# Value projection of head pairs 2 and 3 moved from plain fp32 matmuls to three-part float32r products, with the operand splitting on ScalarE, VectorE and GpSimd

A Trainium2 kernel in raw Bass, reviewed for correctness before it was run.

## The reference

~~~python
import numpy as np
import jax
import jax.numpy as jnp
def _softmax(x, axis=-1):
    return jax.nn.softmax(x, axis=axis)
def _gelu(x):
    return jax.nn.gelu(x, approximate=True)
def _silu(x):
    return jax.nn.silu(x)
def _sigmoid(x):
    return jax.nn.sigmoid(x)
def _layernorm(x, axis=-1, eps=1e-05):
    m = jnp.mean(x, axis=axis, keepdims=True)
    v = jnp.var(x, axis=axis, keepdims=True)
    return (x - m) / jnp.sqrt(v + eps)
def _scatter_add(tgt, idx, src, axis=0):
    return tgt.at[idx].add(src)
def _segment_sum(src, seg, n):
    return jax.ops.segment_sum(src, seg, n)
kernel_name = 'mk_flamingo_gated_d1_seqx_r4_1e13eb'
def setup_inputs(seed: int=0):
    np.random.seed(seed)
    _w = jnp.asarray
    def _rec_inputs():
        import jax
        import jax.numpy as jnp
        _rk = jax.random.key(seed)
        x = -0.0002928 + 1 * jax.random.normal(jax.random.fold_in(_rk, 1), (2, 1024, 256), jnp.float32)
        _lenS = 1024 - jax.random.randint(jax.random.fold_in(_rk, 7), (2,), 0, max(1, 1024 // 4) + 1, jnp.int32)
        _lenS2 = 77 - jax.random.randint(jax.random.fold_in(_rk, 8), (2,), 0, max(1, 77 // 4) + 1, jnp.int32)
        _ctx_1024P = jax.random.normal(jax.random.fold_in(_rk, 11), (2, 16, 256), jnp.float32)
        _ctx_1024c = jax.random.dirichlet(jax.random.fold_in(_rk, 511), 0.3 * jnp.ones((16,), jnp.float32), (2, 77))
        _ctx_1024t = jnp.einsum('bsk,bkd->bsd', _ctx_1024c, _ctx_1024P)
        _ctx_1024t = _ctx_1024t * jax.lax.rsqrt(jnp.mean(jnp.square(_ctx_1024t)) + 1e-12) * 0.953939
        ctx_1024 = -1.52775e-05 + 0.999936 * (_ctx_1024t + 0.3 * jax.random.normal(jax.random.fold_in(_rk, 611), (2, 77, 256), jnp.float32))
        _g = jax.random.normal(jax.random.fold_in(_rk, 9001), (2, 1), jnp.float32)
        _g = jnp.sign(_g) * jnp.maximum(jnp.abs(_g), 1.0) + (_g == 0) * 1.0
        g_xattn = _g[0]
        g_ffn = _g[1]
        return (x, ctx_1024, g_xattn, g_ffn)
    x, ctx_1024, g_xattn, g_ffn = _rec_inputs()
    def _L0_xattn_setup():
        import jax, jax.numpy as jnp
        import numpy as np
        DIM = 256
        NUM_HEADS = 8
        HEAD_DIM = 64
        INNER = NUM_HEADS * HEAD_DIM
        key = jax.random.key(seed)
        ks = jax.random.split(key, 7)
        B, N, M = (8, 128, 1024)
        x = jax.random.normal(ks[0], (B, N, DIM), dtype=jnp.float32)
        context = jax.random.normal(ks[1], (B, M, DIM), dtype=jnp.float32)
        s_in = 1.0 / np.sqrt(DIM)
        s_inner = 1.0 / np.sqrt(INNER)
        Wq = jax.random.normal(ks[2], (DIM, INNER), dtype=jnp.float32) * s_in
        Wk = jax.random.normal(ks[3], (DIM, INNER), dtype=jnp.float32) * s_in
        Wv = jax.random.normal(ks[4], (DIM, INNER), dtype=jnp.float32) * s_in
        Wo = jax.random.normal(ks[5], (INNER, DIM), dtype=jnp.float32) * s_inner
        bo = jax.random.normal(ks[6], (DIM,), dtype=jnp.float32) * 0.01
        return {'x': x, 'context': context, 'Wq': Wq, 'Wk': Wk, 'Wv': Wv, 'Wo': Wo, 'bo': bo}
    _L0_xattn_all = _L0_xattn_setup()
    _L0_xattn_in = {k: v for k, v in _L0_xattn_all.items() if k in ('Wq', 'Wk', 'Wv', 'Wo', 'bo')}
    del _L0_xattn_all
    def _L0_ffn_setup():
        import jax, jax.numpy as jnp
        import numpy as np
        def fixed_quant(x, width, frac_width):
            scale = jnp.float32(2.0 ** frac_width)
            imax = jnp.float32(2 ** (width - 1) - 1)
            imin = jnp.float32(-2 ** (width - 1))
            return jnp.clip(jnp.round(x * scale), imin, imax) / scale
        IN_F, HID_F, OUT_F = (256, 1024, 256)
        B, S = (4, 512)
        ACT_Q = (8, 4)
        W_Q = (8, 6)
        BIAS_Q = (8, 6)
        def quantized_linear(x, w, b):
            xq = fixed_quant(x, *ACT_Q)
            wq = fixed_quant(w, *W_Q)
            bq = fixed_quant(b, *BIAS_Q)
            return jnp.einsum('bsi,oi->bso', xq, wq) + bq
        def quantized_relu(x):
            return jax.nn.relu(fixed_quant(x, *ACT_Q))
        key = jax.random.key(seed)
        k_x, k_w1, k_b1, k_w2, k_b2 = jax.random.split(key, 5)
        x = jax.random.normal(k_x, (B, S, IN_F), dtype=jnp.float32)
        w1 = jax.random.normal(k_w1, (HID_F, IN_F), dtype=jnp.float32) / np.sqrt(IN_F)
        b1 = jax.random.normal(k_b1, (HID_F,), dtype=jnp.float32) / np.sqrt(IN_F)
        w2 = jax.random.normal(k_w2, (OUT_F, HID_F), dtype=jnp.float32) / np.sqrt(HID_F)
        b2 = jax.random.normal(k_b2, (OUT_F,), dtype=jnp.float32) / np.sqrt(HID_F)
        return {'x': x, 'w1': w1, 'b1': b1, 'w2': w2, 'b2': b2}
    _L0_ffn_all = _L0_ffn_setup()
    _L0_ffn_in = {k: v for k, v in _L0_ffn_all.items() if k in ('w1', 'b1', 'w2', 'b2')}
    del _L0_ffn_all
    return {'x': x, 'ctx_1024': ctx_1024, 'g_xattn': g_xattn, 'g_ffn': g_ffn, 'L0_xattn_Wq': _L0_xattn_in['Wq'], 'L0_xattn_Wk': _L0_xattn_in['Wk'], 'L0_xattn_Wv': _L0_xattn_in['Wv'], 'L0_xattn_Wo': _L0_xattn_in['Wo'], 'L0_xattn_bo': _L0_xattn_in['bo'], 'L0_ffn_w1': _L0_ffn_in['w1'], 'L0_ffn_b1': _L0_ffn_in['b1'], 'L0_ffn_w2': _L0_ffn_in['w2'], 'L0_ffn_b2': _L0_ffn_in['b2']}
def reference(x, ctx_1024, g_xattn, g_ffn, L0_xattn_Wq, L0_xattn_Wk, L0_xattn_Wv, L0_xattn_Wo, L0_xattn_bo, L0_ffn_w1, L0_ffn_b1, L0_ffn_w2, L0_ffn_b2):
    import jax
    import jax.numpy as jnp
    def _L0_xattn_ref(x, context, Wq, Wk, Wv, Wo, bo):
        import jax, jax.numpy as jnp
        import numpy as np
        DIM = 256
        NUM_HEADS = 8
        HEAD_DIM = 64
        INNER = NUM_HEADS * HEAD_DIM
        B, N, _ = x.shape
        M = context.shape[1]
        scale = HEAD_DIM ** (-0.5)
        q = (x @ Wq).reshape(B, N, NUM_HEADS, HEAD_DIM).transpose(0, 2, 1, 3)
        k = (context @ Wk).reshape(B, M, NUM_HEADS, HEAD_DIM).transpose(0, 2, 1, 3)
        v = (context @ Wv).reshape(B, M, NUM_HEADS, HEAD_DIM).transpose(0, 2, 1, 3)
        attn = jax.nn.softmax(jnp.einsum('bhnd,bhmd->bhnm', q, k) * scale, axis=-1)
        out = jnp.einsum('bhnm,bhmd->bhnd', attn, v)
        out = out.transpose(0, 2, 1, 3).reshape(B, N, INNER)
        return out @ Wo + bo
    def _L0_ffn_ref(x, w1, b1, w2, b2):
        import jax, jax.numpy as jnp
        import numpy as np
        def fixed_quant(x, width, frac_width):
            scale = jnp.float32(2.0 ** frac_width)
            imax = jnp.float32(2 ** (width - 1) - 1)
            imin = jnp.float32(-2 ** (width - 1))
            return jnp.clip(jnp.round(x * scale), imin, imax) / scale
        IN_F, HID_F, OUT_F = (256, 1024, 256)
        B, S = (4, 512)
        ACT_Q = (8, 4)
        W_Q = (8, 6)
        BIAS_Q = (8, 6)
        def quantized_linear(x, w, b):
            xq = fixed_quant(x, *ACT_Q)
            wq = fixed_quant(w, *W_Q)
            bq = fixed_quant(b, *BIAS_Q)
            return jnp.einsum('bsi,oi->bso', xq, wq) + bq
        def quantized_relu(x):
            return jax.nn.relu(fixed_quant(x, *ACT_Q))
        h = quantized_linear(x, w1, b1)
        h = quantized_relu(h)
        out = quantized_linear(h, w2, b2)
        return out
    x = x + jnp.tanh(g_xattn[0]) * _L0_xattn_ref(_layernorm(x, axis=-1), ctx_1024, L0_xattn_Wq, L0_xattn_Wk, L0_xattn_Wv, L0_xattn_Wo, L0_xattn_bo)
    x = x + jnp.tanh(g_ffn[0]) * _L0_ffn_ref(_layernorm(x, axis=-1), L0_ffn_w1, L0_ffn_b1, L0_ffn_w2, L0_ffn_b2)
    return x
_drawn_inputs = setup_inputs
def setup_inputs(seed=0):
    import zlib
    import numpy as np
    out = dict(_drawn_inputs(seed))
    spreads = {}
    factors = {'L0_xattn_bo': 4.159}
    for name, (base, spread) in spreads.items():
        noise = np.random.default_rng([zlib.crc32(name.encode()), seed]).standard_normal(out[name].shape)
        drawn = base * np.exp(spread * noise) if base else spread * noise
        out[name] = jnp.asarray(drawn.astype(out[name].dtype))
    for name, factor in factors.items():
        out[name] = (out[name] * factor).astype(out[name].dtype)
    return out
~~~

## The kernel before

This version passed the check below.

Parts that the change does not touch are left out, as marked.

~~~python
from contextlib import ExitStack
import concourse.bass as bass
from concourse import mybir
ALU = mybir.AluOpType
ACT = mybir.ActivationFunctionType
AX = mybir.AxisListType
F32 = mybir.dt.float32
BF16 = mybir.dt.bfloat16
F32R = mybir.dt.float32r
I8 = mybir.dt.int8
P = 128
B, N, D = 2, 1024, 256
M = 77
H, HD = 8, 64
INNER = H * HD
F = 1024
DK = D // P
PAIRS = H // 2
HALF = H // 2 * M
HM = H * M
MP = 2 * M
MW = 80
HMP = H * MW
MC = HMP // P
FC = F // P
TB = N // P
TILES = B * TB
TP = TILES // 2
SCALE = float(HD) ** -0.5
EPS = 1e-5
AQ, WQ = 16.0, 64.0
WARM = 7
FIRST_OF = tuple(range(0, TILES, 2))
BIAS_IN = {TILES - 5: (TILES - 9, TILES - 8), TILES - 4: (TILES - 7, TILES - 6), TILES - 3: (TILES - 5, TILES - 4),
           TILES - 2: (TILES - 3,), TILES - 1: (TILES - 2,)}
K_LAST = TILES - 4
HEAD0 = 1
WIN = 32
FLANK = WIN // 2
WINDOWS = HMP // 2 // WIN
EVEN = ((0, 0), (1, 0), (2, 0), (3, 1)), ((4, 1), (5, 2), (2, 1), (7, 2)), ((8, 3), (9, 3), (6, 2), (7, 3))
ODD = ((2, 0), (3, 1), (0, 0), (1, 0)), ((2, 1), (7, 2), (4, 1), (5, 2)), ((6, 2), (7, 3), (8, 3), (9, 3))
assert HEAD0 + M <= MW and HMP % P == 0 and 2 * MW == 5 * WIN and P == 4 * WIN
PARTS = ((0, 0), (0, 1), (1, 0))
LOW_FROM_PSUM = (3,)
LOW_FIRST = ((0, 0), (1, 0), (0, 1))
def flamingo_kernel(nc, x, ctx_in, g_xattn, g_ffn, wq, wk, wv, wo, bo, w1, b1, w2, b2, out):
    x_v = x.rearrange("b (j p t) d -> p b j t d", p=P, t=2)
    out_v = out.rearrange("b (j p t) d -> p b j t d", p=P, t=2)
    with ExitStack() as stack:
        def sb(name, shape, dt=F32):
            return stack.enter_context(nc.sbuf_tensor(name, shape, dt))
        def ps(name, shape):
            return stack.enter_context(nc.psum_tensor(name, shape, F32))
        def sem(name):
            return stack.enter_context(nc.semaphore(name))
        def words_of(name, shape):
            with nc.sbuf_tensor(name + "_words", shape, F32R) as words:
# ... lines 59 to 61 left out
        ctx_sb = sb("ctx_sb", [M, B, D])
        wq_words, wq_sb = words_of("wq_sb", [P, DK, INNER])
        wk_sb = sb("wk_sb", [P, DK, INNER])
        wv_sb = sb("wv_sb", [P, DK, INNER])
        wo_sb = sb("wo_sb", [P, PAIRS, D])
        w1_sb = sb("w1_sb", [P, FC, D])
        w2_sb = sb("w2_sb", [P, DK, F])
        bo_sb = sb("bo_sb", [1, D])
        bo_parts = sb("bo_parts", [1, 2, D], F32R)
        g_sb = sb("g_sb", [P, 2])
        b1_sb = sb("b1_sb", [P, FC])
        b2_sb = sb("b2_sb", [P, D])
        ident = sb("ident", [P, P])
        ident_r = sb("ident_r", [P, P], F32R)
        ident_b = sb("ident_b", [P, P], BF16)
        minus_ident = sb("minus_ident", [P, P], F32R)
        mhalf = sb("mhalf", [P, 4])
        ctxT = sb("ctxT", [P, DK, MP])
        wqT = sb("wqT", [P, PAIRS, D])
        kT = sb("kT", [P, PAIRS, MP])
        vz = sb("vz", [P, B, PAIRS, FLANK + MW + FLANK])
        a_sb = sb("a_sb", [P, 2, B, DK, HM], F32R)
        u_sb = sb("u_sb", [P, 2, B * MC, D], F32R)
        a1_whole = sb("a1_whole", [P, DK, HM])
        u_whole = sb("u_whole", [P, 2, 2 * D])
        w1q = sb("w1q", [P, FC, D], I8)
        w2q = sb("w2q", [P, DK, F], I8)
        w1T = sb("w1T", [P, DK, F], BF16)
        w2T = sb("w2T", [P, FC, D], BF16)
        b1q = sb("b1q", [P, FC], I8)
        b1z = sb("b1z", [P, FC])
        b2q = sb("b2q", [P, D], I8)
        b2_gated = sb("b2_gated", [P, D])
        tg = sb("tg", [P, 2])
        st1 = sb("st1", [P, TILES, 6])
        mv1 = sb("mv1", [P, TILES, 2])
        ve1 = sb("ve1", [P, TILES])
# ... lines 99 to 130 left out
        OWN_BANK = {3: h_ps[:, 1, 0:D], 4: h_ps[:, 0, 0:D]}
# ... lines 132 to 146 left out
        a_banks = {(0, 0): of_ps, (1, 0): sc_ps, (0, 1): tr_banks, (1, 1): h_ps}
        def a_psum_of(c, half, b):
            return a_banks[c, half][:, :, 0:2 * MP].rearrange("p q (j b m) -> p q j b m", j=2, b=B)[:, :, :, b, :]
        def a_part(a, half):
            return a.rearrange("p (q j m) -> p q j m", q=2, m=M)[:, :, 2 * half:2 * half + 2, :]
        a_units = ((0, 0), (1, 0), (0, 1), (1, 1))
        def u_of(b, n, part):
            first, end = ((0, 2), (3, 5), (2, 3))[n]
            return u_sb[:, part, MC * b + first:MC * b + end, :].rearrange("p c n -> p (c n)")
        u_banks = {(0, 0): h_ps[:, 0, :], (0, 1): h_ps[:, 1, :], (0, 2): ffn_ps,
                   (1, 0): h_ps[:, 0, :], (1, 1): h_ps[:, 1, :], (1, 2): ffn_ps}
        x_in = [sem(f"x_in{j}") for j in range(5)]
        ctx_in_sb = sem("ctx_in_sb")
        wk_in = [sem(f"wk_in{c}") for c in range(DK)]
        wq_in, wv_in, wo_in, w1_in, w2_in = (sem(n) for n in (
            "wq_in", "wv_in", "wo_in", "w1_in", "w2_in"))
        g_in, bo_in, b1_in, b2_in = sem("g_in"), sem("bo_in"), sem("b1_in"), sem("b2_in")
        zeroed, ident_set, consts, vz_zero, pad_set = (sem(n) for n in (
            "zeroed", "ident_set", "consts", "vz_zero", "pad_set"))
        ctxT_psum, ctxT_ready = sem("ctxT_psum"), sem("ctxT_ready")
        k_psum, k01_ready, k23_ready = sem("k_psum"), sem("k01_ready"), sem("k23_ready")
        wqT_psum, wqT_even, wqT_odd = sem("wqT_psum"), sem("wqT_even"), sem("wqT_odd")
        a_psum, a_high, a_ready = sem("a_psum"), sem("a_high"), sem("a_ready")
        a1_copied, a1_high, a1_low = sem("a1_copied"), sem("a1_high"), sem("a1_low")
        u_copied, u_low_pool = sem("u_copied"), sem("u_low_pool")
        v_psum, v01_ready, v23_ready = sem("v_psum"), sem("v01_ready"), sem("v23_ready")
        u_psum, u_high, u_ready = sem("u_psum"), sem("u_high"), sem("u_ready")
        u_rest, u_low_act = sem("u_rest"), sem("u_low_act")
        tg_ready, bo_high, bo_low, bo_rows = sem("tg_ready"), sem("bo_high"), sem("bo_low"), sem("bo_rows")
        w1_rounded, w2_rounded, wT_psum, w1T_ready, w2T_ready = (sem(n) for n in (
            "w1_rounded", "w2_rounded", "wT_psum", "w1T_ready", "w2T_ready"))
        b1_step, b1_ready, b2_step, b2_ready = sem("b1_step"), sem("b1_ready"), sem("b2_step"), sem("b2_ready")
        st1_done, mv1_ready, ve1_ready, rstd1_ready = (sem(n) for n in (
            "st1_done", "mv1_ready", "ve1_ready", "rstd1_ready"))
        xT_rest = sem("xT_rest")
        xn_first, xn_ready, xT_psum, xT_high, xT_ready = sem("xn_first"), sem("xn_ready"), sem("xT_psum"), sem("xT_high"), sem("xT_ready")
        scores_ready, max_ready, centered, exp_done = sem("scores_ready"), sem("max_ready"), sem("centered"), sem("exp_done")
        den_ready, rden_ready, probs_ready = sem("den_ready"), sem("rden_ready"), sem("probs_ready")
        pT_rest = sem("pT_rest")
# ... lines 186 to 196 left out
        def live(T):
            return 0 <= T < TILES
        def centred(T, bank):
            return 2 * T + bank + 1 if T < 2 else T + 3
        @block.sync
        def _(sp):
# ... lines 203 to 205 left out
            sp.dma_start(x_sb[:, 0:2, :], x_v[:, 0, 0, :, :]).then_inc(x_in[0], 16)
            sp.dma_start(wv_sb[:, :, :], wv.rearrange("(c p) n -> p c n", p=P)).then_inc(wv_in, 16)
            sp.dma_start(x_sb[:, 2:4, :], x_v[:, 0, 1, :, :]).then_inc(x_in[1], 16)
            sp.dma_start(x_sb[:, 4:6, :], x_v[:, 0, 2, :, :]).then_inc(x_in[2], 16)
# ... lines 210 to 230 left out
        def _(pool):
            nc.gpsimd.memset(ident[:, :], 0.0).then_inc(zeroed, 1)
            pool.wait_ge(zeroed, 1)
            nc.gpsimd.affine_select(out=ident[:, :], in_=ident[:, :], compare_op=ALU.not_equal, fill=1.0, base=0,
                                    pattern=[[-1, P]], channel_multiplier=1).then_inc(ident_set, 1)
            pool.wait_ge(ident_set, 1)
            nc.gpsimd.tensor_copy(ident_r[:, :], ident[:, :]).then_inc(consts, 1)
            nc.gpsimd.tensor_copy(ident_b[:, :], ident[:, :]).then_inc(consts, 1)
            nc.gpsimd.memset(mhalf[:, :], -0.5).then_inc(consts, 1)
            nc.gpsimd.tensor_scalar(minus_ident[:, :], ident[:, :], -1.0, 1.0, ALU.mult, ALU.mult).then_inc(consts, 1)
            def rstd_first(first, end):
                t = slice(first, end)
                pool.wait_ge(mv1_ready, end)
                if first == 0:
                    pool.wait_ge(consts, 3)
                nc.gpsimd.tensor_scalar(ve1[:, t], mv1[:, t, 1], EPS, 1.0, ALU.add, ALU.mult).then_inc(ve1_ready, 1)
                pool.wait_ge(ve1_ready, len([T for T in FIRST_OF if T <= first]))
                nc.gpsimd.tensor_tensor(rstd1[:, t], ve1[:, t], mhalf[:, 0:end - first], ALU.pow).then_inc(rstd1_ready, end - first)
            def softmax_scale(T):
                pool.wait_ge(rden_ready, T + 1)
                nc.gpsimd.tensor_tensor(probs_v(T), probs_v(T), rden[:, T % 2, :].unsqueeze(2).to_broadcast([P, H, M]),
                                        ALU.mult).then_inc(probs_ready, 1)
            def normalise_second(T):
                i = T % 2
                if T == TILES - 1:
                    pool.wait_ge(ve2_dve, 2)
                else:
                    pool.wait_ge(mv2_ready, T + 1)
                    variance_second(T)
                nc.gpsimd.tensor_tensor(rstd2[:, i, :], ve2[:, i, :], mhalf[:, 0:1], ALU.pow).then_inc(rstd2_ready, 1)
                if T + 2 == TILES - 1:
                    softmax_scale(T + 2)
                pool.wait_ge(rstd2_ready, T + 1)
                if T >= 2:
                    pool.wait_ge(yT_psum, T - 1)
                nc.gpsimd.tensor_scalar(yq[:, i, :], x_sb[:, T, :], nm2[:, i, 0:1], rstd2[:, i, 0:1],
                                        ALU.add, ALU.mult).then_inc(yq_ready, 1)
            def variance_second(T):
                i = T % 2
                nc.gpsimd.tensor_scalar(ve2[:, i, :], mv2[:, i, 1:2], EPS, 1.0 / (AQ * AQ), ALU.add, ALU.mult).then_inc(ve2_ready, 1)
                nc.gpsimd.tensor_scalar(nm2[:, i, :], mv2[:, i, 0:1], -1.0, 1.0, ALU.mult, ALU.mult).then_inc(ve2_ready, 1)
                pool.wait_ge(ve2_ready, 2 * T + 2)
            def a1_parts(c):
                pool.wait_ge(a1_copied, 3 + c)
                nc.gpsimd.tensor_copy(a_sb[:, 0, 1, c, :], a1_whole[:, c, :]).then_inc(a1_high, 1)
                pool.wait_ge(a1_high, c + 1)
                nc.gpsimd.tensor_tensor(a_sb[:, 1, 1, c, :], a1_whole[:, c, :], a_sb[:, 0, 1, c, :].bitcast(F32),
                                        ALU.subtract).then_inc(a1_low, 1)
            def u_low(b, n):
                pool.wait_ge(u_high, 3 * b + n + 1)
                pool.wait_ge(u_copied, 1 if b == 0 else 2 + n)
                nc.gpsimd.tensor_tensor(u_of(b, n, 1), u_whole[:, n, :], u_of(b, n, 0).bitcast(F32),
                                        ALU.subtract).then_inc(u_low_pool, 1)
            def bias_parts():
                pool.wait_ge(bo_in, 16)
                nc.gpsimd.tensor_copy(bo_parts[:, 0, :], bo_sb[:, :]).then_inc(bo_high, 1)
                pool.wait_ge(bo_high, 1)
                nc.gpsimd.tensor_tensor(bo_parts[:, 1, :], bo_sb[:, :], bo_parts[:, 0, :].bitcast(F32),
                                        ALU.subtract).then_inc(bo_low, 1)
            def bias_rows(b):
                if b == 0:
                    pool.wait_ge(bo_low, 1)
                    pool.wait_ge(u_ready, 1)
                else:
                    pool.wait_ge(u_low_pool, 2)
                nc.gpsimd.tensor_copy(u_sb[0:1, :, MC * b, :], bo_parts[:, :, :].bitcast(F32)).then_inc(bo_rows, 1)
            def hidden_widen(k, n):
                p, half = k // 2, k % 2
                pool.wait_ge(hid_rounded, 2 * k + 1 + n if k <= K_LAST else K_LAST + k + 2)
                c = 4 * half + 2 * n
                nc.gpsimd.tensor_copy(hid[:, p, c:c + 2, :, :].rearrange("p c i r -> p (c i r)"),
                                      hid_q[:, (2 * k + n) % 4, :]).then_inc(hid_ready, 1)
            def hidden_bias():
                pool.wait_ge(b1_in, 16)
                nc.gpsimd.tensor_scalar(b1q[:, :], b1_sb[:, :], WQ, 1.0, ALU.mult, ALU.mult).then_inc(b1_step, 1)
                pool.wait_ge(b1_step, 1)
                nc.gpsimd.tensor_scalar(b1z[:, :], b1q[:, :], AQ / WQ, 1.0, ALU.mult, ALU.mult).then_inc(b1_ready, 1)
            def output_bias():
                pool.wait_ge(b2_in, 16)
                nc.gpsimd.tensor_scalar(b2q[:, :], b2_sb[:, :], WQ, 1.0, ALU.mult, ALU.mult).then_inc(b2_step, 1)
                pool.wait_ge(b2_step, 1)
                pool.wait_ge(tg_ready, 1)
                nc.gpsimd.tensor_scalar(b2_gated[:, :], b2q[:, :], 1.0 / WQ, tg[:, 1:2], ALU.mult, ALU.mult).then_inc(b2_ready, 1)
            def add_bias(T):
                if T == 0:
                    pool.wait_ge(b2_ready, 1)
                pool.wait_ge(yq_ready, T + 1)
                nc.gpsimd.tensor_tensor(x_sb[:, T, :], x_sb[:, T, :], b2_gated[:, :], ALU.add).then_inc(bias_added, 1)
            rstd_first(0, 2)
            a1_parts(0)
            bias_parts()
            softmax_scale(0)
            u_low(0, 1)
            bias_rows(0)
            rstd_first(2, 4)
            hidden_bias()
            for s in range(TILES):
                if 1 <= s <= 4:
                    softmax_scale(s + 1)
                if live(s - 1):
                    normalise_second(s - 1)
                if live(s + 2) and not 1 <= s <= 4:
                    softmax_scale(s + 1)
                if s == 0:
                    a1_parts(1)
                if s % 2 == 1 and s < TILES - 4:
                    rstd_first(s + 3, s + 5)
                if s == 1:
# ... lines 339 to 354 left out
        def _(act):
            def xT_copy(T):
                act.wait_ge(xT_psum, T + 1)
                nc.scalar.copy(xT[:, T % 2, 0, :, :].rearrange("p c n -> p (c n)"), xT_of(T)).then_inc(xT_high, 1)
            def xT_low_copy(T):
                act.wait_ge(xT_rest, T - 2)
                nc.scalar.copy(xT[:, T % 2, 1, :, :].rearrange("p c n -> p (c n)"), xT_of(T)).then_inc(xT_ready, 1)
            def minus_centred(T):
                act.wait_ge(mv1_ready, T + 1)
# ... lines 364 to 370 left out
            def a_copy(n):
                c, half = a_units[n]
                act.wait_ge(a_psum, n + 1)
                nc.scalar.copy(a_part(a_sb[:, 0, 0, c, :], half), a_psum_of(c, half, 0)).then_inc(a_high, 1)
            def a1_copy(n):
                c, half = a_units[n]
                act.wait_ge(a_psum, n + 1)
                if half == 1:
                    act.wait_ge(a_ready, n + 1)
                nc.scalar.copy(a_part(a1_whole[:, c, :], half), a_psum_of(c, half, 1)).then_inc(a1_copied, 1)
            def u_copy_whole(b, n):
                act.wait_ge(u_psum, 3 * b + n + 1)
                if (b, n) == (1, 1):
                    act.wait_ge(u_low_pool, 1)
                nc.scalar.copy(u_whole[:, n, :], u_banks[b, n]).then_inc(u_copied, 1)
            def u_copy(b, n):
                act.wait_ge(u_psum, 3 * b + n + 1)
                nc.scalar.copy(u_of(b, n, 0), u_banks[b, n]).then_inc(u_high, 1)
            def u_low_copy():
                act.wait_ge(u_rest, 1)
                nc.scalar.copy(u_of(1, 2, 1), u_banks[1, 2]).then_inc(u_low_act, 1)
            def pT_copy(T):
                act.wait_ge(pT_psum, T + 1)
                nc.scalar.copy(pT[:, T % 2, 0, :], pT_ps).then_inc(pT_high, 1)
            def pT_low_copy(T):
                act.wait_ge(pT_rest, 1 + LOW_FROM_PSUM.index(T))
                nc.scalar.copy(pT[:, T % 2, 1, :], pT_ps).then_inc(pT_low, 1)
            def hidden_round(k, n):
                p, half = k // 2, k % 2
# ... lines 400 to 418 left out
                for h in halves:
                    nc.scalar.activation(dst[:, 1024 * h:1024 * h + 1024], src[:, 1024 * h:1024 * h + 1024], ACT.Copy,
                                         scale=WQ).then_inc(done, 1)
            def w1T_copy():
                act.wait_ge(wT_psum, 1)
                src = wT_ps.bitcast(I8).rearrange("p (n c) -> p c n", c=DK)
                for c in range(DK):
                    nc.scalar.activation(w1T[:, c, :], src[:, c, :], ACT.Copy, scale=1 / WQ).then_inc(w1T_ready, 1)
            def w2T_copy():
                act.wait_ge(wT_psum, 2)
                src = wT_ps.bitcast(I8).rearrange("p (q n e) -> p e q n", q=4, e=2)
                dst = w2T[:, :, :].rearrange("p (q e) n -> p e q n", e=2)
                for e in range(2):
                    nc.scalar.activation(dst[:, e, :, :], src[:, e, :, :], ACT.Copy, scale=1 / (WQ * AQ)).then_inc(w2T_ready, 1)
            act.dma_start(ctx_sb[:, 1, :], ctx_in[1, :, :]).then_inc(ctx_in_sb, 16)
            act.dma_start(wk_sb[:, 1, :], wk[P:2 * P, :]).then_inc(wk_in[1], 16)
            act.wait_ge(ctxT_psum, 1)
            nc.scalar.copy(ctxT[:, :, :].rearrange("p c n -> p (c n)"), sc_ps[:, 0, 0:DK * MP]).then_inc(ctxT_ready, 1)
            act.wait_ge(k_psum, 1)
            nc.scalar.copy(kT[:, 0:2, :], k_banks[0][:, :, 0:MP]).then_inc(k01_ready, 1)
            for j in range(0, PAIRS, 2):
                act.wait_ge(wqT_psum, j + 1)
                nc.scalar.activation(wqT[:, j, :], q_banks[j], ACT.Copy, scale=-SCALE).then_inc(wqT_even, 1)
            a_copy(0)
            a1_copy(0)
            a_copy(1)
            a1_copy(1)
            a_copy(2)
            a_copy(3)
            for T in range(2):
                act.wait_ge(xT_psum, 2)
                nc.scalar.copy(xT[:, T, 0, :, :].rearrange("p c n -> p (c n)"), of_ps[:, 0, D * T:D * T + D]).then_inc(xT_high, 1)
            a1_copy(2)
            a1_copy(3)
            act.wait_ge(vz_zero, 1)
            act.wait_ge(v_psum, 1)
            nc.scalar.copy(values_of(0), values_psum(0)).then_inc(v01_ready, 1)
            minus_centred(2)
            act.wait_ge(v_psum, 2)
            nc.scalar.copy(values_of(1), values_psum(1)).then_inc(v23_ready, 1)
            exponentials(0)
            xT_copy(2)
# ... lines 461 to 524 left out
        def _(dve):
            nc.vector.memset(vz[:, :, :, :], 0.0).then_inc(vz_zero, 1)
            for i in range(2):
                pads = probs[:, i, :].rearrange("p (h m) -> p h m", m=MW)
                nc.vector.memset(pads[:, :, HEAD0 + M:MW], 0.0).then_inc(pad_set, 1)
                nc.vector.memset(pads[:, 1:H, 0:HEAD0], 0.0).then_inc(pad_set, 1)
                nc.vector.memset(pads[:, 0, 0:HEAD0], 1.0).then_inc(pad_set, 1)
            def stats_first(first, end):
                for T in range(first, end):
                    dve.wait_ge(x_in[min(T, TB) // 2], 16)
                    nc.vector.bn_stats(st1[:, T, :], x_sb[:, T, :]).then_inc(st1_done, 1)
                for T in range(first, end):
                    dve.wait_ge(st1_done, T + 1)
                    nc.vector.bn_aggr(mv1[:, T, :], st1[:, T, :]).then_inc(mv1_ready, 1)
            def maxima(T, banks):
                i, h = T % 2, slice(H // 2 * banks[0], H // 2 * banks[-1] + H // 2)
                dve.wait_ge(scores_ready, 2 * T + banks[-1] + 1)
                nc.vector.tensor_reduce(mx[:, i, h].rearrange("p (a h) -> p a h", a=len(banks)),
                                        sc_v[:, banks[0]:banks[-1] + 1, :, :], AX.X, ALU.max).then_inc(max_ready, 1)
            def subtract_maxima(T, banks):
                i, h = T % 2, slice(H // 2 * banks[0], H // 2 * banks[-1] + H // 2)
                dve.wait_ge(max_ready, 2 * T + banks[-1] + 1 if T < 2 else T + 3)
                if T >= 2:
                    dve.wait_ge(pT_psum, T - 1)
                nc.vector.tensor_tensor(probs_v(T)[:, h, :].rearrange("p (a h) m -> p a h m", a=len(banks)),
                                        sc_v[:, banks[0]:banks[-1] + 1, :, :],
                                        mx[:, i, h].rearrange("p (a h) -> p a h", a=len(banks)).unsqueeze(3)
                                        .to_broadcast([P, len(banks), H // 2, M]), ALU.subtract).then_inc(centered, 1)
            def center(T, banks=(0, 1)):
                maxima(T, banks)
                subtract_maxima(T, banks)
            def denominators(T):
                i = T % 2
                dve.wait_ge(exp_done, T + 1)
                nc.vector.tensor_reduce(den[:, i, :], probs_v(T), AX.X,
                                        ALU.add).then_inc(den_ready, 1)
                dve.wait_ge(den_ready, T + 1)
                nc.vector.reciprocal(rden[:, i, :], den[:, i, :]).then_inc(rden_ready, 1)
            def a_low(n):
                c, half = a_units[n]
                dve.wait_ge(a_high, n + 1)
                if half == 0:
                    dve.wait_ge(a1_copied, n + 1)
                nc.vector.tensor_tensor(a_part(a_sb[:, 1, 0, c, :], half), a_psum_of(c, half, 0),
                                        a_part(a_sb[:, 0, 0, c, :], half).bitcast(F32), ALU.subtract).then_inc(a_ready, 1)
            def u_low(b, n):
                dve.wait_ge(u_high, 3 * b + n + 1)
                nc.vector.tensor_tensor(u_of(b, n, 1), u_banks[b, n], u_of(b, n, 0).bitcast(F32), ALU.subtract).then_inc(u_ready, 1)
            def rowsT_low(T):
                i = T % 2
                dve.wait_ge(xT_high, T + 1)
                nc.vector.tensor_tensor(xT[:, i, 1, :, :].rearrange("p c n -> p (c n)"), xT_ps,
                                        xT[:, i, 0, :, :].rearrange("p c n -> p (c n)").bitcast(F32),
                                        ALU.subtract).then_inc(xT_ready, 1)
            def probsT_low(T):
                dve.wait_ge(pT_high, T + 1)
                if live(T + 3) and T + 3 not in OWN_BANK:
                    dve.wait_ge(xT_high, T + 4)
                nc.vector.tensor_tensor(pT[:, T % 2, 1, :], pT_ps, pT[:, T % 2, 0, :].bitcast(F32),
                                        ALU.subtract).then_inc(pT_low, 1)
            def residual(T):
                dve.wait_ge(attn_psum, T + 1)
                nc.vector.scalar_tensor_tensor(out=x_sb[:, T, :], in0=attn_ps, scalar=tg[:, 0:1], in1=x_sb[:, T, :],
                                               op0=ALU.mult, op1=ALU.add).then_inc(x1_ready, 1)
            def stats_second(T):
                dve.wait_ge(x1_ready, T + 1)
                nc.vector.bn_stats(st2[:, T % 2, :], x_sb[:, T, :]).then_inc(st2_done, 1)
                dve.wait_ge(st2_done, T + 1)
                nc.vector.bn_aggr(mv2[:, T % 2, :], st2[:, T % 2, :]).then_inc(mv2_ready, 1)
            def result(T):
                dve.wait_ge(bias_added, T + 1)
                dve.wait_ge(ffn_psum, T + 1)
                nc.vector.scalar_tensor_tensor(out=x_sb[:, T, :], in0=ffn_of(T), scalar=tg[:, 1:2], in1=x_sb[:, T, :],
                                               op0=ALU.mult, op1=ALU.add).then_inc(result_ready, 1)
            def hidden_round(k):
                dve.wait_ge(hid_psum, 2 * k + 2)
                if k == K_LAST + 1:
                    dve.wait_ge(hid_ready, 2 * K_LAST)
                else:
                    dve.wait_ge(hid_ready_dve, k - K_LAST)
                for c in range(2):
                    chunk = 4 * (k % 2) + 2 + c
                    ins = nc.vector.tensor_scalar(hid_q[:, (2 * k + 1) % 4, D * c:D * c + D], h_ps[:, 1, D * c:D * c + D],
                                                  b1z[:, chunk:chunk + 1], 0.0, ALU.add, ALU.max)
                ins.then_inc(hid_rounded_dve, 1)
            def hidden_widen(k, n):
                if k == K_LAST:
                    dve.wait_ge(hid_rounded, 2 * k + n + 1)
                else:
                    dve.wait_ge(hid_rounded_dve, k - K_LAST)
                c = 4 * (k % 2) + 2 * n
                nc.vector.tensor_copy(hid[:, k // 2, c:c + 2, :, :].rearrange("p c i r -> p (c i r)"),
                                      hid_q[:, (2 * k + n) % 4, :]).then_inc(hid_ready_dve, 1)
            for j in range(1, PAIRS, 2):
                dve.wait_ge(wqT_psum, j + 1)
                nc.vector.tensor_scalar(wqT[:, j, :], q_banks[j], -SCALE, 1.0, ALU.mult, ALU.mult).then_inc(wqT_odd, 1)
            dve.wait_ge(k_psum, 2)
            nc.vector.tensor_copy(kT[:, 2:4, :], k_banks[1][:, :, 0:MP]).then_inc(k23_ready, 1)
            stats_first(0, 2)
            for T in range(2):
                dve.wait_ge(mv1_ready, T + 1)
                nc.vector.tensor_scalar(xn[:, T, :], x_sb[:, T, :], mv1[:, T, 0:1], -1.0, ALU.subtract,
                                        ALU.mult).then_inc(xn_first, 1)
            for n in range(len(a_units)):
                a_low(n)
            dve.wait_ge(xT_high, 2)
            nc.vector.tensor_tensor(xT[:, :, 1, :, :].rearrange("p i c n -> p i (c n)"),
                                    of_ps[:, 0, :].rearrange("p (i n) -> p i n", i=2),
                                    xT[:, :, 0, :, :].rearrange("p i c n -> p i (c n)").bitcast(F32),
                                    ALU.subtract).then_inc(xT_ready, 2)
            stats_first(2, 3)
            center(0, (0,))
# ... lines 637 to 645 left out
            u_low(0, 2)
            dve.wait_ge(tg_ready, 1)
            for s in range(TILES):
                if live(s - 1):
# ... lines 650 to 668 left out
            last = (TILES - 1) % 2
            dve.wait_ge(mv2_ready, TILES)
            nc.vector.tensor_scalar(ve2[:, last, :], mv2[:, last, 1:2], EPS, 1.0 / (AQ * AQ), ALU.add, ALU.mult).then_inc(ve2_dve, 1)
            nc.vector.tensor_scalar(nm2[:, last, :], mv2[:, last, 0:1], -1.0, 1.0, ALU.mult, ALU.mult).then_inc(ve2_dve, 1)
            hidden_widen(K_LAST, 0)
            result(TILES - 6)
# ... lines 675 to 679 left out
            hidden_widen(K_LAST + 2, 1)
            result(TILES - 4)
            hidden_round(K_LAST + 3)
            hidden_widen(K_LAST + 3, 1)
            for T in range(TILES - 3, TILES):
                result(T)
        @block.tensor
        def _(pe):
            def warm_up(cols):
                nc.tensor.matmul(of_ps[:, 1, 0:cols], nc.const_aps.tensor(1.0, [P, P], BF16),
                                 nc.const_aps.tensor(1.0, [P, cols], BF16), start=True, stop=True)
            def keysT(w, done, pairs, bank):
                for j in pairs:
                    at = MP * (j % 2)
                    for c in range(DK):
                        ins = nc.tensor.matmul(bank[:, at:at + MP], w[:, c, P * j:P * j + P], ctxT[:, c, :],
                                               start=(c == 0), stop=(c == DK - 1))
                ins.then_inc(done, 1)
            def keys(c, pairs):
                for j in pairs:
                    ins = nc.tensor.matmul(k_banks[j // 2][:, j % 2, 0:MP], wk_sb[:, c, P * j:P * j + P], ctxT[:, c, :],
                                           start=(c == 0), stop=(c == DK - 1))
                if c == DK - 1:
                    ins.then_inc(k_psum, 1)
            def score_weights(c, half):
                for j in range(2 * half, 2 * half + 2):
                    for q in range(2):
                        rows, at = slice(HD * q, HD * q + HD), MP * (j % 2)
                        ins = nc.tensor.matmul(a_banks[c, half][:, q, at:at + MP], wqT[rows, j, P * c:P * c + P],
                                               kT[rows, j, :], start=True, stop=True, tile_position=(HD * q, 0))
                ins.then_inc(a_psum, 1)
            def output_window(b, q, w, j):
                rows, at = slice(HD * q, HD * q + HD), FLANK + WIN * w - MW * j
                chunk, row = (WINDOWS * q + w) // 4, WIN * ((WINDOWS * q + w) % 4)
                bank, col = ((0, 0), (0, D), (2, 0), (1, 0), (1, D))[chunk]
                two = w % 5 == 2
                start, stop = not two or j % 2 == 0, not two or j % 2 == 1
                return nc.tensor.matmul(u_banks[b, bank][row:row + WIN, col:col + D], vz[rows, b, j, at:at + WIN],
                                        wo_sb[rows, j, :], start=start, stop=stop,
                                        tile_position=(HD * q, row))
            def output_weights(b):
# ... lines 721 to 727 left out
                odd.then_inc(u_psum, 2)
            def subtract_high(bank, high, done):
                cols = high.shape[-1]
                nc.tensor.matmul(bank[:, 0:cols], minus_ident[:, :], high, start=False, stop=True,
# ... lines 732 to 831 left out
            def hidden(k):
# ... lines 833 to 838 left out
                for n in range(2):
# ... lines 840 to 849 left out
                    ins.then_inc(hid_psum, 1)
            def ffn_half(T, half):
                p, i = T // 2, T % 2
                k = 2 * p + half
# ... lines 854 to 914 left out
                    if (j, c) == (0, 1):
                        pe.wait_ge(k23_ready, 1)
                    score_weights(c, j)
            pe.wait_ge(a_ready, 1)
            pe.wait_ge(a1_copied, 1)
            for T in range(2):
                pe.wait_ge(xn_first, T + 1)
                for c in range(DK):
                    ins = nc.tensor.transpose(of_ps[:, 0, D * T + P * c:D * T + P * c + P].bitcast(F32R),
                                              xn_words[:, T, P * c:P * c + P], ident_r[:, :])
                ins.then_inc(xT_psum, 1)
            pe.wait_ge(wv_in, 16)
            keysT(wv_sb, v_psum, (0, 1), v_banks[0])
            pe.wait_ge(a_high, len(a_units))
            pe.wait_ge(a_ready, 2)
            pe.wait_ge(a1_copied, 2)
            scores(0)
            pe.wait_ge(a1_copied, 3)
            keysT(wv_sb, v_psum, (2, 3), v_banks[1])
            rowsT(2)
            pe.wait_ge(wo_in, 16)
            pe.wait_ge(v01_ready, 1)
            pe.wait_ge(a1_copied, 4)
            output_weights(0)
            scores(1)
            for s in range(TILES):
                if live(s + 3):
                    rowsT(s + 3)
                probsT(s)
                if s == 1:
                    weights1T()
                if s == 2:
                    pe.wait_ge(w1T_ready, 2)
                    output_weights(1)
                if s == 3:
                    output_weights_rest()
                if s >= 4:
# ... lines 952 to 981 left out
_INS = ['x', 'ctx_1024', 'g_xattn', 'g_ffn', 'L0_xattn_Wq', 'L0_xattn_Wk', 'L0_xattn_Wv', 'L0_xattn_Wo', 'L0_xattn_bo',
        'L0_ffn_w1', 'L0_ffn_b1', 'L0_ffn_w2', 'L0_ffn_b2']
_OUTS = [((2, 1024, 256), 'float32')]
def kernel(**inputs):
# ... lines 986 to 991 left out
    for name in _INS:
        a = _np.ascontiguousarray(inputs[name])
        arrays[f"in_{name}_dram"] = a
        args.append(nc.dram_tensor(f"in_{name}_dram", a.shape, _mybir.dt.from_np(a.dtype), kind="ExternalInput").ap())
    for i, (shape, dtype) in enumerate(_OUTS):
        dt = _mybir.dt.from_np(_np.dtype(dtype))
        args.append(nc.dram_tensor(f"out_{i}_dram", shape, dt, kind="ExternalOutput").ap())
# ... lines 999 to 1003 left out
~~~

## The change

The second half of the value projection, `wv` against the transposed context for pairs 2 and 3, is replaced by float32r matmuls on high and low parts, as the kernel already does elsewhere through `PARTS`. ScalarE takes a rounded copy of the context transpose from PSUM, and VectorE subtracts it from the fp32 copy to get the remainder. GpSimd splits the needed half of `wv_sb` early, in time it has free. TensorE then accumulates high·high, high·low and low·high into the same bank as before, which keeps near-fp32 accuracy with cheaper matmul passes.

~~~diff
--- before.py
+++ after.py
@@ -76,8 +76,10 @@
         ident_b = sb("ident_b", [P, P], BF16)
         minus_ident = sb("minus_ident", [P, P], F32R)
         mhalf = sb("mhalf", [P, 4])
         ctxT = sb("ctxT", [P, DK, MP])
+        ctxT_r = sb("ctxT_r", [P, 2, DK, MP], F32R)
+        wv_r = sb("wv_r", [P, 2, DK, INNER], F32R)
         wqT = sb("wqT", [P, PAIRS, D])
         kT = sb("kT", [P, PAIRS, MP])
         vz = sb("vz", [P, B, PAIRS, FLANK + MW + FLANK])
         a_sb = sb("a_sb", [P, 2, B, DK, HM], F32R)
@@ -163,8 +165,9 @@
         g_in, bo_in, b1_in, b2_in = sem("g_in"), sem("bo_in"), sem("b1_in"), sem("b2_in")
         zeroed, ident_set, consts, vz_zero, pad_set = (sem(n) for n in (
             "zeroed", "ident_set", "consts", "vz_zero", "pad_set"))
         ctxT_psum, ctxT_ready = sem("ctxT_psum"), sem("ctxT_ready")
+        ctxT_high, ctxT_low, wv_high, wv_low = sem("ctxT_high"), sem("ctxT_low"), sem("wv_high"), sem("wv_low")
         k_psum, k01_ready, k23_ready = sem("k_psum"), sem("k01_ready"), sem("k23_ready")
         wqT_psum, wqT_even, wqT_odd = sem("wqT_psum"), sem("wqT_even"), sem("wqT_odd")
         a_psum, a_high, a_ready = sem("a_psum"), sem("a_high"), sem("a_ready")
         a1_copied, a1_high, a1_low = sem("a1_copied"), sem("a1_high"), sem("a1_low")
@@ -315,9 +318,17 @@
                 if T == 0:
                     pool.wait_ge(b2_ready, 1)
                 pool.wait_ge(yq_ready, T + 1)
                 nc.gpsimd.tensor_tensor(x_sb[:, T, :], x_sb[:, T, :], b2_gated[:, :], ALU.add).then_inc(bias_added, 1)
+            def value_weights_parts(half):
+                n = slice(2 * P * half, 2 * P * half + 2 * P)
+                pool.wait_ge(wv_in, 16)
+                nc.gpsimd.tensor_copy(wv_r[:, 0, :, n], wv_sb[:, :, n]).then_inc(wv_high, 1)
+                pool.wait_ge(wv_high, 1)
+                nc.gpsimd.tensor_tensor(wv_r[:, 1, :, n], wv_sb[:, :, n], wv_r[:, 0, :, n].bitcast(F32),
+                                        ALU.subtract).then_inc(wv_low, 1)
             rstd_first(0, 2)
+            value_weights_parts(1)
             a1_parts(0)
             bias_parts()
             softmax_scale(0)
             u_low(0, 1)
@@ -433,8 +444,9 @@
             act.dma_start(ctx_sb[:, 1, :], ctx_in[1, :, :]).then_inc(ctx_in_sb, 16)
             act.dma_start(wk_sb[:, 1, :], wk[P:2 * P, :]).then_inc(wk_in[1], 16)
             act.wait_ge(ctxT_psum, 1)
             nc.scalar.copy(ctxT[:, :, :].rearrange("p c n -> p (c n)"), sc_ps[:, 0, 0:DK * MP]).then_inc(ctxT_ready, 1)
+            nc.scalar.copy(ctxT_r[:, 0, :, :].rearrange("p c n -> p (c n)"), sc_ps[:, 0, 0:DK * MP]).then_inc(ctxT_high, 1)
             act.wait_ge(k_psum, 1)
             nc.scalar.copy(kT[:, 0:2, :], k_banks[0][:, :, 0:MP]).then_inc(k01_ready, 1)
             for j in range(0, PAIRS, 2):
                 act.wait_ge(wqT_psum, j + 1)
@@ -614,8 +626,11 @@
                     dve.wait_ge(hid_rounded_dve, k - K_LAST)
                 c = 4 * (k % 2) + 2 * n
                 nc.vector.tensor_copy(hid[:, k // 2, c:c + 2, :, :].rearrange("p c i r -> p (c i r)"),
                                       hid_q[:, (2 * k + n) % 4, :]).then_inc(hid_ready_dve, 1)
+            dve.wait_ge(ctxT_high, 1)
+            nc.vector.tensor_tensor(ctxT_r[:, 1, :, :], ctxT[:, :, :], ctxT_r[:, 0, :, :].bitcast(F32),
+                                    ALU.subtract).then_inc(ctxT_low, 1)
             for j in range(1, PAIRS, 2):
                 dve.wait_ge(wqT_psum, j + 1)
                 nc.vector.tensor_scalar(wqT[:, j, :], q_banks[j], -SCALE, 1.0, ALU.mult, ALU.mult).then_inc(wqT_odd, 1)
             dve.wait_ge(k_psum, 2)
@@ -694,8 +709,18 @@
                     for c in range(DK):
                         ins = nc.tensor.matmul(bank[:, at:at + MP], w[:, c, P * j:P * j + P], ctxT[:, c, :],
                                                start=(c == 0), stop=(c == DK - 1))
                 ins.then_inc(done, 1)
+            def values_by_parts(pairs, bank):
+                pe.wait_ge(ctxT_low, 1)
+                pe.wait_ge(wv_low, 1)
+                for j in pairs:
+                    at = MP * (j % 2)
+                    for p, q in PARTS:
+                        for c in range(DK):
+                            ins = nc.tensor.matmul(bank[:, at:at + MP], wv_r[:, p, c, P * j:P * j + P], ctxT_r[:, q, c, :],
+                                                   start=(c, p, q) == (0, *PARTS[0]), stop=(c, p, q) == (DK - 1, *PARTS[-1]))
+                ins.then_inc(v_psum, 1)
             def keys(c, pairs):
                 for j in pairs:
                     ins = nc.tensor.matmul(k_banks[j // 2][:, j % 2, 0:MP], wk_sb[:, c, P * j:P * j + P], ctxT[:, c, :],
                                            start=(c == 0), stop=(c == DK - 1))
@@ -929,9 +954,9 @@
             pe.wait_ge(a_ready, 2)
             pe.wait_ge(a1_copied, 2)
             scores(0)
             pe.wait_ge(a1_copied, 3)
-            keysT(wv_sb, v_psum, (2, 3), v_banks[1])
+            values_by_parts((2, 3), v_banks[1])
             rowsT(2)
             pe.wait_ge(wo_in, 16)
             pe.wait_ge(v01_ready, 1)
             pe.wait_ge(a1_copied, 4)
~~~

## The check

The check is the build for the chip, then a run in the instruction-level simulator with its race detector on. The run must end, and the outputs must be finite and agree with the reference within bounds. The ways it can end:

A. it passes
B. a data race: two accesses to the same memory (SBUF, PSUM or DRAM) that nothing orders, a PSUM bank conflict among them
C. a semaphore race: a wait that different increments can meet, or an increment or clear that is not ordered with a wait and can change what the wait sees
D. deadlock or hang: instructions wait on each other for ever, whether the build finds the cycle, the simulator stops, or the run times out
E. NaN or inf turns up in an output or on the way
F. wrong values: finite, but they differ from the reference by more than the check allows
G. a read of memory that was never written or still holds another tile's data, or an access out of bounds
H. the build refuses the kernel: no space, an operand or instruction that the hardware rules do not allow, or a check of the builder such as low-precision accumulation
I. the chip stops the program with an error

## The review, before the run

**PSUM: second reader of `sc_ps` (least trusted place).** The context transpose sits in `sc_ps[:, 0, 0:DK * MP]`, which is 308 columns of one bank. Before the change, ScalarE read it once and the read carried `ctxT_ready`. TensorE needs that semaphore before it can use `ctxT`, so any later matmul into the bank was ordered behind the read.

The change adds a second ScalarE read of the same columns, `nc.scalar.copy(ctxT_r[:, 0, :, :]..., sc_ps[:, 0, 0:DK * MP]).then_inc(ctxT_high, 1)`, after `ctxT_ready` has fired. No TensorE wait on `ctxT_high` is added. The nearest is `pe.wait_ge(ctxT_low, 1)` inside `values_by_parts`, far later. What matters is whether TensorE writes `sc_ps` bank 0 between `ctxT_ready` and its next wait on a later ScalarE increment.

`k_banks` is defined in lines left out, but the code gives it away. In the score-weight loop, `if (j, c) == (0, 1): pe.wait_ge(k23_ready, 1)` stands directly before `score_weights(1, 0)`, whose target is `a_banks[1, 0]`, that is `sc_ps`. Half 0 reads only `kT` pairs 0 and 1, so that unit does not need `k23_ready` for data; data would need it only at half 1. The sensible reason is that `k_banks[1]` is `sc_ps` and VectorE must empty it first.

Then `keys(c, (2, 3))` writes `sc_ps[:, 0, 0:154]` for pair 2. That matmul needs only `ctxT_ready` and the `wk` chunk. The next ScalarE increments, `k01_ready` and `wqT_even`, are needed only by the score weights, after all keys. Nothing visible orders the second copy's read before this write. In time the copy may well finish first, about 480 cycles at 1.2 GHz or 400 ns, so values would probably stay right. The accesses are still unordered, on the same bank and partitions. The Trainium skill's "PSUM" page says to guard by bank and quadrant, and that TensorE writing while ScalarE reads there is a collision.

**VectorE low part.** It waits on `ctxT_high`. ScalarE completes in order, so both `ctxT` and `ctxT_r[:, 0]` are written by then. Safe.

**GpSimd split.** It waits on `wv_in` at 16 (one DMA) and `wv_high` before the subtraction. TensorE waits on `wv_low`. Safe.

**Coverage.** `n` for half 1 is 256:512. Pairs 2 and 3 read columns 256:384 and 384:512. The unwritten half of `wv_r` is never read.

**Accumulation flags.** `start` is true only at (c, p, q) = (0, 0, 0) and `stop` only at (1, 1, 0), six matmuls per pair. The second pair's start clears the bank's bits after the first pair has finished, as in `keysT`. Safe.

**Counts.** `v_psum` still reaches 2: one from `keysT` and one here. The four new semaphores each get one increment and are waited at 1. No semaphore race.

**Target bank.** `a1_copied` ≥ 3 implies `a_ready` ≥ 3 for the half-1 unit, so `v_banks[1]` is released as before.

**Deadlock.** ScalarE reaches `ctxT_high` after `ctxT_psum` alone. VectorE's new first wait depends only on that. GpSimd waits on a DMA and statistics that do not depend on the values. No cycle.

**Space.** New tensors take 2464 + 8192 = 10656 bytes per partition. A rough total near 197 KiB stays under the usable 208 KiB, with some uncertainty over hidden tensors.

**Numerics and dtypes.** Only low·low is dropped. Matmul operands are written as float32r, and subtractions read through `.bitcast(F32)`, following existing patterns. 154 columns is even and fits a bank.

Chances: A 0.17, B 0.73, C 0.01, D 0.02, E 0.01, F 0.02, G 0.01, H 0.02, I 0.01.

Forecast: B

## The result

The version failed with a data race.

~~~text
PsumBankConflict: PSUM bank conflict (core 0): PE WRITE(sc_ps) and the earlier Activation READ(sc_ps) both use PSUM bank 0, partitions 0-31, and nothing orders them: the earlier instruction is Activation instruction #4 and engine PE is only synchronized with Activation instructions through #3. Two engines may not access one 2048-byte PSUM bank within the same 32-partition quadrant at the same time, reads included and whether or not their bytes overlap (here partitions 0-127 on Activation and 0-127 on PE): the bank is one single-ported RAM per partition and the hardware does not arbitrate. On trn2 the NEFF runs to completion and NRT reports TRAINIUM_NC_ERROR_TYPE_PSUM_COLLISION (NRT_EXEC_COMPLETED_WITH_ERR, code 1004), a colliding read can return corrupted data and a colliding Activation or DVE write is mostly dropped; measured for every pairing of a PE write, an Activation read or write and a DVE read or write in one block, clean across quadrants and across banks. Order the two with a semaphore wait, or put them on different banks. (neuron-cc's scheduler fences such pairs, in a pass concourse does not run; Tile serializes the accesses to each PSUM bank.)
Prior Instruction I-420 : ACT TensorCopy out=[dt.float32r@ctxT_r_set:[[616, 128], [1, 308]]] in=[dt.float32@sc_ps_set:[[1024, 128], [1, 308]]]  update:S[ctxT_high]++1
Current Instruction I-1296 :  PE Matmult out=[dt.float32@sc_ps_set:[[1024, 128], [1, 154]]] in=[dt.float32@ctxT_set:[[308, 128], [1, 154]], dt.float32@wk_sb_set+256:[[1024, 128], [1, 128]]] start_tensor_calc=True stop_tensor_calc=False tile_size=(128, 128) tile_position=(0, 0) 
~~~

## The repair

A later version passed the same check. Against the failing version:

~~~diff
--- before.py
+++ after.py
@@ -439,19 +439,20 @@
                 act.wait_ge(wT_psum, 2)
                 src = wT_ps.bitcast(I8).rearrange("p (q n e) -> p e q n", q=4, e=2)
                 dst = w2T[:, :, :].rearrange("p (q e) n -> p e q n", e=2)
                 for e in range(2):
                     nc.scalar.activation(dst[:, e, :, :], src[:, e, :, :], ACT.Copy, scale=1 / (WQ * AQ)).then_inc(w2T_ready, 1)
             act.dma_start(ctx_sb[:, 1, :], ctx_in[1, :, :]).then_inc(ctx_in_sb, 16)
             act.dma_start(wk_sb[:, 1, :], wk[P:2 * P, :]).then_inc(wk_in[1], 16)
             act.wait_ge(ctxT_psum, 1)
             nc.scalar.copy(ctxT[:, :, :].rearrange("p c n -> p (c n)"), sc_ps[:, 0, 0:DK * MP]).then_inc(ctxT_ready, 1)
-            nc.scalar.copy(ctxT_r[:, 0, :, :].rearrange("p c n -> p (c n)"), sc_ps[:, 0, 0:DK * MP]).then_inc(ctxT_high, 1)
+            act.wait_ge(ctxT_ready, 1)
+            nc.scalar.copy(ctxT_r[:, 0, :, :], ctxT[:, :, :]).then_inc(ctxT_high, 1)
             act.wait_ge(k_psum, 1)
             nc.scalar.copy(kT[:, 0:2, :], k_banks[0][:, :, 0:MP]).then_inc(k01_ready, 1)
             for j in range(0, PAIRS, 2):
                 act.wait_ge(wqT_psum, j + 1)
                 nc.scalar.activation(wqT[:, j, :], q_banks[j], ACT.Copy, scale=-SCALE).then_inc(wqT_even, 1)
             a_copy(0)
             a1_copy(0)
             a_copy(1)
             a1_copy(1)
~~~

## Why

The fault is the second ScalarE read of the context transpose out of PSUM, added by the change:

`nc.scalar.copy(ctxT_r[:, 0, :, :].rearrange("p c n -> p (c n)"), sc_ps[:, 0, 0:DK * MP]).then_inc(ctxT_high, 1)`

It stands directly after the existing copy of the same 308 columns into `ctxT`, which carries `ctxT_ready`. Before the change, `ctxT_ready` meant two things at once: `ctxT` was filled, and ScalarE had finished with bank 0 of `sc_ps`. With a second read behind that increment, only the first meaning still holds.

TensorE goes on to write the key projection. The message's matmul writes `sc_ps` columns 0 to 153, reads `ctxT` from its first column, and takes its weights at `wk_sb_set+256`. An offset of 256 in `wk_sb` is c = 0, pair 2. `start_tensor_calc=True` and `stop_tensor_calc=False` agree with c = 0 of two. So this is `keys(0, ...)` reaching j = 2, writing `k_banks[1][:, 0, 0:MP]`, and `k_banks[1]` begins in `sc_ps` bank 0.

The order of events is as follows. ScalarE completes the copy into `ctxT` and increments `ctxT_ready`. TensorE may then issue the pair 2 key matmul. ScalarE may still be reading bank 0 for `ctxT_r`, and its completion is announced through `ctxT_high`.

In the code shown, the only consumer of `ctxT_high` is VectorE, at `dve.wait_ge(ctxT_high, 1)`. The new code carries that to TensorE through `ctxT_low`, at `pe.wait_ge(ctxT_low, 1)` in `values_by_parts`, long after the key matmuls. Later ScalarE and VectorE increments, such as `wqT_even` and `wqT_odd`, would carry it too, but the message shows that no such order had reached TensorE by this matmul. This is what the tool reports: the read is Activation instruction #4, and TensorE is synchronized with Activation only through #3. It fits that #3 is the copy into `ctxT`. TensorE's own wait on `ctxT_ready` is in lines left out.

The repair cures the fault by removing the second PSUM read. The copy becomes `nc.scalar.copy(ctxT_r[:, 0, :, :], ctxT[:, :, :]).then_inc(ctxT_high, 1)`, which reads SBUF. ScalarE's last read of the transpose in `sc_ps` is again the one that carries `ctxT_ready`, so the existing ordering covers TensorE's write. `ctxT` is an fp32 copy of the fp32 bank, so the high part rounds the same values.

The line `act.wait_ge(ctxT_ready, 1)` does not remove the bank conflict. It is there because the new source was written by the preceding ScalarE instruction, and program order alone does not make such a read safe. Dropping the `rearrange` from the destination has nothing to do with the fault. The repair changes nothing else, so the rest of the new value path passed as it stood.

Making TensorE wait on `ctxT_high` before the pair 2 and 3 keys should also order the two accesses (not run). It would hold those matmuls behind a copy whose result they do not use.

The message reports a missing order. It does not show whether the two accesses overlapped in simulated time, nor whether any value came out wrong.

## On a chip

Yes, whenever the key matmul starts while the second copy is still reading: the Trainium skill's page on PSUM says that TensorE writing a bank and quadrant which ScalarE is reading raises a collision error (status 1004), and that colliding readers mostly get wrong data. Here that could put wrong values into the high part of the context transpose. Whether the two would overlap in a given run on a chip is not shown.

## The review in hindsight

The review named the fault, its cause and its letter. The deciding step was to ask what `ctxT_ready` had guaranteed to TensorE and to see that the new read falls after that increment.

The second step was to find the next writer of the bank although the definition of `k_banks` is left out. `if (j, c) == (0, 1): pe.wait_ge(k23_ready, 1)` guards `score_weights(1, 0)`, which needs no data from pairs 2 and 3, so the likely purpose of the wait was to free `sc_ps`. The message confirms that `k_banks[1]` lies there, with a pair 2 key matmul on `sc_ps`.

One remark has little under it: "In time the copy may well finish first, about 480 cycles at 1.2 GHz or 400 ns, so values would probably stay right." It gives a length for the copy and none for what TensorE does between `ctxT_ready` and the pair 2 matmul, so the comparison is not made. The forecast did not depend on it, since the review went on to say that the accesses are unordered either way.

## What to carry to other kernels

When a change adds a second reader of a PSUM bank, find the semaphore that frees the bank for its next writer and check that the new read completes before that increment. An increment attached to the first of two reads says nothing about the second, even when both run on the same engine. If the first read already put the data in SBUF unchanged, take the second copy from there, with a wait on the first copy's semaphore even on the same engine. Check the next access by another engine anywhere in the bank and quadrant, reads included, not only the next use of the same data.
